# A change to a kernel

A Trainium2 kernel in raw Bass. Each change is traced through the code before it is run; then its result is given, and at the end why.

## The inputs

From the reference program:

~~~python
kernel_name = 'mk_gnn_preln_d2_gnn_r32_a006a5'
~~~

The reference program's inputs, by name, type and shape:

~~~text
x: float32 [3125, 64]
src: int32 [103125]
dst: int32 [103125]
edge_attr_32: float32 [103125, 32]
L0_gnn_W_att: float32 [4, 64, 64]
L0_gnn_a_src: float32 [4, 64]
L0_gnn_a_dst: float32 [4, 64]
L0_gnn_W_g: float32 [64, 64]
L0_gnn_b_g: float32 [64]
L0_gnn_W_w: float32 [128, 64]
L0_gnn_b_w: float32 [64]
L1_gnn_W1: float32 [5, 64, 128]
L1_gnn_b1: float32 [5, 128]
L1_gnn_W2: float32 [5, 128, 64]
L1_gnn_b2: float32 [5, 64]
L1_gnn_We1: float32 [5, 32, 64]
L1_gnn_be1: float32 [5, 64]
L1_gnn_We2: float32 [5, 64, 64]
L1_gnn_be2: float32 [5, 64]
L1_gnn_res_w: float32 [5]
L1_gnn_dot_scale: float32 [5]
L1_gnn_ln_g: float32 [5, 64]
L1_gnn_ln_b: float32 [5, 64]
~~~

## The kernel

This version passes the check below. Parts that the changes do not touch are left out, as marked.

~~~python
from contextlib import ExitStack
import numpy as np
import concourse.bass as bass
from concourse import mybir
from concourse.alu_op_type import AluOpType as ALU
ACT = mybir.ActivationFunctionType
AX = mybir.AxisListType
F32 = mybir.dt.float32
BF16 = mybir.dt.bfloat16
F16 = mybir.dt.float16
I32 = mybir.dt.int32
P = 128
N, F, E, ED = 3125, 64, 103125, 32
H, L = 4, 5
F2 = 2 * F
K = 8
SL = 4
T = -(-E // (P * K)) * K
EP = P * T
CH = T // K
# ... lines 21 to 27 stand in the diff
NJ = 25
NQ = N // NJ
GJ = 5
NG = NJ // GJ
# ... lines 32 to 53 left out
class Steps:
    def __init__(self, eng, sem, base=0):
        self.eng, self.sem, self.base, self.n = eng, sem, base, 0
    def done(self, ins):
        self.n += 1
        ins.then_inc(self.sem, 1)
        return self.n
    def wait(self, n):
        self.eng.wait_ge(self.sem, self.base + n)
    def then(self, ins):
        self.wait(self.done(ins))
def build(nc, x, src, dst, attr, W_att, a_src, a_dst, W_g, b_g, W_w, b_w, W1, b1, W2, b2, We1, be1, We2, be2,
          res_w, dot_scale, ln_g, ln_b, out):
    ctx = ExitStack()
    with ctx:
        def sb(name, shape, dt=F32):
            return ctx.enter_context(nc.sbuf_tensor(name, shape, dt))
        def sem(name):
            return ctx.enter_context(nc.semaphore(name))
        def dram(name, shape, dt=F32):
            return nc.dram_tensor(name, shape, dt, kind="Internal").ap()
        attr_last = dram("attr_last", (T, ED))
        table1 = dram("table1", (N, W1R))
        table2 = dram("table2", (N, W2R))
        tableh = dram("tableh", (N, F))
        rows1 = dram("rows1", (EP + 1, F))
        rows2 = dram("rows2", (EP + 1, WG))
# ... lines 81 to 86 stand in the diff
        dst_f = sb("dst_f", [P, T])
        mask = sb("mask", [P, T])
        penalty = sb("penalty", [P, 3 * T + 1])
        pen = penalty[:, 0:T + 1]
        pen_first = penalty[:, T + 1:2 * T + 1]
        pen_last = penalty[:, 2 * T + 1:]
        parts = penalty[0:NQ, 0:NJ * 3 * F // 2].bitcast(BF16)\
            .rearrange("q (j a f) -> q j a f", j=NJ, a=3)
        es_w = sb("es_w", [P, T, H])
# ... lines 96 to 99 left out
        sm_a = union[:, 0:T * H].rearrange("p (t h) -> p t h", h=H)
        sm_b = union[:, T * H:2 * T * H].rearrange("p (t h) -> p t h", h=H)
        d25 = union[:, 2 * T * H:2 * T * H + T]
        drem = union[:, 2 * T * H + T:2 * T * H + 2 * T]
        reached = union[:, 2 * T * H:2 * T * H + H * P].rearrange("p (h n) -> p h n", h=H)
        zeros = union[:, 0:T * H // 2]
# ... lines 106 to 133 left out
        after = 2 * K * WG
        rest2 = stage[0:NQ, after + T * H:after + T * H + NJ * F].rearrange("q (j f) -> q j f", j=NJ)
        highest = stage[:, after:after + T * H].rearrange("p (t h) -> p t h", h=H)
        from_right = gring[:, 0:T * H].rearrange("p (t h) -> p t h", h=H)
        used = [0]
# ... lines 139 to 145 stand in the diff
        cat2 = gring[0:NQ, 0:2 * GJ * (H + 1) * F].rearrange("q (b k w) -> q b k w", b=2, k=GJ)
        aT = gring[:, 2 * GJ * (H + 1) * F:2 * GJ * (H + 1) * F + 6 * NQ].rearrange("p (b c q) -> p b c q", b=2, c=3)
        msgg = part(K * F).rearrange("p (k f) -> p k f", k=K)
        yp = part(GJ * NQ).rearrange("p (k n) -> p k n", k=GJ)
        z = part(GJ * NQ).rearrange("p (k n) -> p k n", k=GJ)
        cur_n = part(CN)
        cur = part(CP)
        hsb = part(NJ * F)[0:NQ, :].rearrange("q (j f) -> q j f", j=NJ)
# ... lines 154 to 160 left out
        ident = sb("ident", [P, P])
# ... lines 162 to 205 left out
        psum = ctx.enter_context(nc.psum_tensor("psum", [P, 8, 512], F32))
# ... lines 207 to 209 left out
        attr_padded, ed_zeroed = sem("attr_padded"), sem("ed_zeroed")
# ... lines 211 to 213 left out
        h0_ready, h0_T, h0_Tsb, es_ps, es_sb, t1_out = (sem(n) for n in (
            "h0_ready", "h0_T", "h0_Tsb", "es_ps", "es_sb", "t1_out"))
# ... lines 216 to 220 left out
        crossq_ready, cross_T, cross_sb = sem("crossq_ready"), sem("cross_T"), sem("cross_sb")
        slots_ready, ed_scattered, ed0_in, edx_in = sem("slots_ready"), sem("ed_scattered"), sem("ed0_in"), sem("edx_in")
        agg_in = [sem(f"agg_in{g}") for g in range(NG)]
        c1_ready, c1_used, t2_ready, t2h_ready, t2_out = (sem(n) for n in (
            "c1_ready", "c1_used", "t2_ready", "t2h_ready", "t2_out"))
# ... lines 226 to 234 left out
        cur_n_ready, cur_ready, z_sb = sem("cur_n_ready"), sem("cur_ready"), sem("z_sb")
        xT_ps, xT_sb, y_ps, y_sb, h_ps, h_sb, table_out = (sem(n) for n in (
# ... lines 237 to 242 stand in the diff
        cg_ready, cg_used = sem("cg_ready"), sem("cg_used")
        src_cols_set, src_T_ps, src_T_sb, pe_src_out = (sem(n) for n in (
# ... lines 245 to 249 left out
        found1_ps, found1_sb, hot1_done, parts1_ready, dst_used = (sem(n) for n in (
            "found1_ps", "found1_sb", "hot1_done", "parts1_ready", "dst_used"))
        hot_done, parts_ready, be_steps = sem("hot_done"), sem("parts_ready"), sem("be_steps")
        out_ready, out_done = sem("out_ready"), sem("out_done")
        def chunk_rows(rows, c, width):
            return rows[0:EP, :].rearrange("(p t) w -> p t w", p=P)[:, bass.ds(c * K, K), 0:width]
        def node_rows(table):
            return table.rearrange("(q j) w -> q j w", j=NJ)
# ... lines 258 to 261 left out
        def _(sp):
# ... lines 263 to 273 left out
            for g in range(NG):
                sp.wait_ge(es_sb, 2 * g + 2)
                sp.dma_start(node_rows(table1)[:, grp(g), :], t1[:, grp(g), :]).then_inc(t1_out, 16)
# ... lines 277 to 286 left out
            sp.dma_start(attr_last[LAST:T, :].rearrange("(a b) d -> a (b d)", a=rows), zeros[0:rows, 0:pad // rows * ED])\
                .then_inc(ed_zeroed, 16)
            sp.dma_start(attr_last[0:LAST, :], attr[(P - 1) * T:E, :]).then_inc(attr_padded, 16)
# ... lines 290 to 306 left out
            sp.dma_start(pe_src[P:, :], src_T[0:PE_COLS - P, 1, :]).then_inc(pe_src_out, 16)
            def load_src(c, s, m):
# ... lines 309 to 318 stand in the diff
                sp.sem_inc(run1_free, 1)
# ... lines 320 to 327 stand in the diff
            for c in range(FULL, CH):
# ... lines 329 to 335 stand in the diff
                    sp.wait_ge(t2h_ready, 1)
# ... lines 337 to 339 left out
            sp.dma_start(sm_a, ed_edges[0:EP, :].rearrange("(p t) h -> p t h", p=P)).then_inc(edx_in, 16)
# ... lines 341 to 347 stand in the diff
                sp.sem_inc(run2_free, 1)
            sp.sem_inc(run2_free, 2)
# ... lines 350 to 354 left out
            sp.sem_inc(rows2_all, 1)
# ... lines 356 to 359 left out
            for q in range(4):
                col = C_E1 + (q // 2) * P + (q % 2) * F
                loads.append((pack[q * ED:(q + 1) * ED, :, CN + col:CN + col + F], We1.rearrange("l a d -> a l d")))
# ... lines 363 to 366 left out
            assert len(loads) == N_PACK
# ... lines 368 to 379 stand in the diff
                sp.wait_ge(rowsg_out, (l * CH + c + 1) * 16)
                sp.sem_inc(rung_free, 1)
# ... lines 382 to 385 left out
            def edge_loads(l, more):
# ... lines 387 to 417 stand in the diff
                store_table(l + 1)
# ... lines 419 to 423 left out
        def _(pool):
            def settle():
                pool.sem_inc(passed[0], 1)
            pool.memset(src_i[:, :], 0).then_inc(pads_set, 1)
            pool.memset(dst_i[:, :], 4095).then_inc(pads_set, 1)
            pool.memset(ident[:, :], 0.0).then_inc(consts_set, 1)
# ... lines 430 to 433 left out
            pool.affine_select(out=ident[:, :], in_=ident[:, :], compare_op=ALU.not_equal, fill=1.0, base=0,
                               pattern=[[-1, P]], channel_multiplier=1).then_inc(consts_set, 1)
            pool.affine_select(out=below[:, :], in_=below[:, :], compare_op=ALU.is_gt, fill=0.0, base=0,
                               pattern=[[-1, P]], channel_multiplier=1).then_inc(consts_set, 1)
            pool.affine_select(out=above[:, :], in_=above[:, :], compare_op=ALU.is_gt, fill=0.0, base=0,
                               pattern=[[1, P]], channel_multiplier=-1).then_inc(consts_set, 1)
            pool.iota(q25[:, :], [[NJ, NQ]], base=0, channel_multiplier=0,
                      allow_small_or_imprecise_dtypes=True).then_inc(consts_set, 1)
            pool.iota(jcol[:, :], [[1, NJ]], base=0, channel_multiplier=0,
                      allow_small_or_imprecise_dtypes=True).then_inc(consts_set, 1)
            pool.iota(bound[:, :], [[T, P]], base=T, channel_multiplier=0,
                      allow_small_or_imprecise_dtypes=True).then_inc(consts_set, 1)
            pool.iota(spare[:, :], [[1, NJ]], base=EP, channel_multiplier=NJ,
# ... lines 447 to 456 left out
            pool.iota(node_id[:, :, :], [[1, NJ], [0, P]], base=-MID, channel_multiplier=NJ,
                      allow_small_or_imprecise_dtypes=True).then_inc(consts_set, 1)
# ... lines 459 to 469 stand in the diff
                for c in range(FULL, CH):
                    gather_chunk(idx_ready, base + (c + 1), table, ring, ready, c % SL, on_pe)
            def gather_nodes(rows, to, arrived):
                for j in range(NJ):
                    pool.indirect_dma_start(to[:, j, :], None, rows,
                                            bass.IndirectOffsetOnAxis(ap=last_i[:, j:j + 1], axis=0))\
                        .then_inc(arrived[j // GJ], 16)
            pool.wait_ge(t1_out, NG * 16)
            gather_pass(idx1, 0, table1, gather1, g1_ready, ON_PE1)
# ... lines 479 to 481 left out
            settle()
# ... lines 483 to 485 left out
            settle()
            for j in range(NJ):
                pool.indirect_dma_start(ed_edges, bass.IndirectOffsetOnAxis(ap=slot_i[:, j:j + 1], axis=0),
                                        ed_sb[:, j, :], None).then_inc(ed_scattered, 16)
            pool.indirect_dma_start(ed0[:, :], None, ed_nodes,
                                    bass.IndirectOffsetOnAxis(ap=dst_i[:, 0:1], axis=0)).then_inc(ed0_in, 16)
# ... lines 492 to 505 left out
        def es_group(act, copy, g):
# ... lines 507 to 511 left out
            copy(t1[:, grp(g), F:F + H], scores[:, :, 0:H]).then_inc(es_sb, 1)
            copy(ed_sb[:, grp(g), :], scores[:, :, H:2 * H]).then_inc(es_sb, 1)
        @block.scalar
        def _(act):
            copy = nc.scalar.copy
            def settle():
                act.sem_inc(passed[2], 1)
# ... lines 519 to 521 left out
            copy(wattT[:, :, :], psum[0:F, 0, 0:H * F].rearrange("p (h i) -> p h i", h=H)).then_inc(v_Tsb, 1)
            act.wait_ge(v_ps, 1)
            copy(vvec[:, :], psum[0:F, 1, 0:2 * H]).then_inc(v_sb, 1)
            act.wait_ge(consts_set, N_CONSTS)
            for g in range(NG):
                act.wait_ge(ln_var, g + 1)
                ln_sqrt(g).then_inc(ln_std, 1)
                if g:
                    es_group(act, copy, g - 1)
            es_group(act, copy, NG - 1)
            copy(t2[:, :, F:2 * F], t1[:, :, 0:F]).then_inc(t2h_ready, 1)
            act.wait_ge(src_T_ps, 1)
            copy(src_T[:, 0, :], psum[:, 6, 0:P])
            copy(src_T[0:PE_COLS - P, 1, :], psum[0:PE_COLS - P, 6, P:2 * P]).then_inc(src_T_sb, 1)
            act.wait_ge(weights_in, N_WEIGHTS * 16)
            act.wait_ge(consts_set, N_CONSTS)
# ... lines 538 to 547 stand in the diff
                    found1_copy(i * SL + s, s)
            for c in range(FULL, CH):
                found1_copy(c, c % SL)
            for j in range(NJ):
                act.wait_ge(cross_T, j + 1)
                copy(cross[:, j, :], psum[:, 2 + j % 2, 0:NQ]).then_inc(cross_sb, 1)
# ... lines 554 to 560 stand in the diff
                for k in range(ON_ACT):
                    for h in range(H):
                        weight = es_w[:, bass.ds(c * K + k, 1), h]
# ... lines 564 to 566 left out
                copy(gather2[:, s, K - m:, 0:2 * F], psum[:, 2 + s % 2, 0:m * 2 * F].rearrange("p (m w) -> p m w", w=2 * F))\
                    .then_inc(found2_sb, 1)
                act.wait_ge(found2_sb, c + 3)
                settle()
                copy(msg2[:, s % 2, :, 0:F], gather2[:, s, :, 0:F]).then_inc(hopcopy, 1)
            act.wait_ge(w_ready, 1)
            act.wait_ge(parts2_ready, 1)
            act.sem_inc(found2_sb, 2)
# ... lines 575 to 579 left out
            for j in range(NJ + 1):
                if j < NJ:
                    act.wait_ge(aT_ps, j + 1)
                    copy(aT[:, j % 2, 0:2, :], psum[:, 5, 0:2 * P].rearrange("p (c q) -> p c q", c=2)[:, :, 0:NQ])
                    copy(aT[0:F, j % 2, 2, :], psum[0:F, 5, 2 * P:2 * P + NQ]).then_inc(aT_sb, 1)
# ... lines 585 to 593 left out
            def node_weights(l):
                copy(cur_n[:, :], pack[:, bass.ds(l, 1), 0:CN].rearrange("p a c -> p (a c)")).then_inc(cur_n_ready, 1)
            def edge_weights(l):
                copy(cur[:, 0:CE], pack[:, bass.ds(l, 1), CN:].rearrange("p a c -> p (a c)")).then_inc(cur_ready, 1)
                copy(cur_be[:, :], be_parts[:, bass.ds(l, 1), :].rearrange("p a f -> p (a f)")).then_inc(cur_ready, 1)
# ... lines 599 to 602 left out
            def copy_xT(l, g):
                act.wait_ge(xT_ps, l * NG + (g + 1))
                copy(hT[:, :, :], psum[0:F, 0:2, :].rearrange("p b n -> p (b n)")[:, 0:GJ * P]
                     .rearrange("p (k n) -> p k n", n=P)[:, :, 0:NQ]).then_inc(xT_sb, 1)
            def biased(l, g):
                act.wait_ge(y_ps, l * NG + (g + 1))
                y = psum[:, 2:4, :].rearrange("p b n -> p (b n)")[:, 0:GJ * P]\
# ... lines 610 to 618 stand in the diff
                        .then_inc(ye_sb, 1)
# ... lines 620 to 640 stand in the diff
            def node_acts(l, more):
                if more:
                    act.wait_ge(e_ready, l * CH + CH)
                    settle()
# ... lines 645 to 653 left out
                if more:
                    act.wait_ge(h_ps, l * NG + 2 * NG)
                    settle()
# ... lines 657 to 673 left out
        def _(pe):
            mm = nc.tensor.matmul
            def settle():
                pe.sem_inc(passed[1], 1)
            pe.wait_ge(consts_set, N_CONSTS)
            pe.wait_ge(att_in, 48)
            for h in range(H):
                ins = nc.tensor.transpose(psum[0:F, 0, h * F:(h + 1) * F], watt[:, h, :], ident[0:F, 0:F])
            ins.then_inc(v_T, 1)
            pe.wait_ge(v_Tsb, 1)
            for a in range(2):
                for h in range(H):
                    ins = mm(psum[0:F, 1, a * H + h:a * H + h + 1], wattT[:, h, :], avec[:, a, h:h + 1],
                             start=True, stop=True)
            ins.then_inc(v_ps, 1)
            def transpose_group(x_tile, bank, signal):
                for k in range(GJ):
                    ins = nc.tensor.transpose(psum[0:F, bank + k // 4, (k % 4) * P:(k % 4) * P + NQ],
                                              x_tile[:, k, :], ident[0:NQ, 0:NQ])
                ins.then_inc(signal, 1)
            for g in range(NG):
# ... lines 695 to 701 left out
                for k in range(GJ):
                    ins = mm(psum[0:NQ, 1, 64 + k * 2 * H:64 + (k + 1) * 2 * H], hT[:, k, :], vvec[:, :],
                             start=True, stop=True)
                ins.then_inc(es_ps, 1)
            pe.wait_ge(diag_ready, 1)
            for a in range(2):
                ins = mm(psum[:, 0, a * P:(a + 1) * P], ones[:, :], diag[:, a, :], start=True, stop=True)
            ins.then_inc(bc_ready, 1)
            pe.wait_ge(src_cols_set, 1)
            nc.tensor.transpose(psum[:, 6, 0:P], src_cols[:, 0:P], ident[:, :])
# ... lines 712 to 727 stand in the diff
                for k in range(K):
                    ins = mm(degree, hot_q[:, s % 2, k, :], hot_j[:, s % 2, k, :], start=False, stop=False)
                ins.then_inc(hot_used, 1)
            pe.sem_inc(hot_used, 2)
            pe.wait_ge(parts1_ready, 1)
# ... lines 733 to 743 stand in the diff
            mm(psum[0:NQ, 4, 0:1], above[0:NQ, 0:NQ], incl[:, NJ - 1:NJ], start=True, stop=True).then_inc(rowoff_ps, 1)
            pe.wait_ge(crossq_ready, 1)
            for j in range(NJ):
                if j >= 2:
                    pe.wait_ge(cross_sb, j - 1)
                nc.tensor.transpose(psum[:, 2 + j % 2, 0:NQ], crossq[:, j, :], ident[0:NQ, 0:NQ]).then_inc(cross_T, 1)
            def tails_group(g, tail, ready, used, base):
                if g >= 3:
                    pe.wait_ge(used, base + (g - 2))
                    settle()
                for k in range(GJ):
                    ins = mm(psum[0:NQ, 4 + g % 3, k * F:(k + 1) * F], cross[:, g * GJ + k, :], tail,
                             start=True, stop=True)
                ins.then_inc(ready, 1)
            def tails(tail, ready, used, base):
                for g in range(NG):
                    tails_group(g, tail, ready, used, base)
# ... lines 761 to 764 left out
            pe.wait_ge(cross_sb, NJ)
# ... lines 766 to 776 stand in the diff
                            for part in range(3):
                                ins = mm(o, hot[:, b, j, m, :], of[:, j, part, 0:F],
                                         start=(j == 0 and part == 0), stop=(j == NJ - 1 and part == 2))
                ins.then_inc(found2_ps, 1)
# ... lines 781 to 789 stand in the diff
            tail2 = run2[:, (CH - 1) % 2, K - 1, :]
# ... lines 791 to 796 left out
            for i in range(NJ + 2):
                if i < NJ:
# ... lines 799 to 804 left out
                    for c in range(3):
                        w = P if c < 2 else F
                        ins = nc.tensor.transpose(psum[0:w, 5, c * P:c * P + NQ],
                                                  cat2[:, i // GJ % 2, i % GJ, c * P:c * P + w], ident[0:NQ, 0:NQ])
                    ins.then_inc(aT_ps, 1)
                if i >= 2:
# ... lines 811 to 817 left out
                    ins = mm(o, catT[:, :], ww_sb[:, :], start=False, stop=True)
                    if k == GJ - 1:
                        ins.then_inc(x1_ps, 1)
# ... lines 821 to 830 left out
            def node_mlp(l, tail):
                pe.wait_ge(cur_n_ready, l + 1)
                settle()
                transpose_x(l, 0)
                for g in range(NG):
                    pe.wait_ge(xT_sb, l * NG + (g + 1))
                    settle()
                    for k in range(GJ):
                        ins = mm(psum[:, 2 + k // 4, (k % 4) * P:(k % 4) * P + NQ], cur_n[0:F, C_W1:C_W1 + F2], hT[:, k, :],
                                 start=True, stop=True)
                    ins.then_inc(y_ps, 1)
# ... lines 842 to 848 left out
                    settle()
                    for k in range(GJ):
                        ins = mm(psum[0:NQ, 7, k * F:(k + 1) * F], yp[:, k, :], cur_n[:, C_W2:C_W2 + F], start=True, stop=True)
                    ins.then_inc(h_ps, 1)
# ... lines 853 to 877 stand in the diff
                                         start=(j == 0 and part == 0), stop=(j == NJ - 1 and part == 2))
                    ins.then_inc(found_ps, 1)
                def second_half(c, b):
                    pe.wait_ge(ye_sb, (l * CH + c + 1) * 2)
                    settle()
                    mm(psum[:, 2 + b, :], ones16[:, :], cur_be[:, :].unsqueeze(1).to_broadcast([96, K, F]),
                       start=True, stop=False, skip_group_check=True)
                    for u in range(4):
                        o = psum[:, 2 + b, u * P:(u + 1) * P]
                        mm(o, act_p[:, b, u * P:(u + 1) * P], cur[:, C_E2:C_E2 + P], start=False, stop=False, skip_group_check=True)
                        ins = mm(o, act_n[:, b, u * P:(u + 1) * P], cur[:, C_E2N:C_E2N + P], start=False,
# ... lines 889 to 914 stand in the diff
            tail_g = run1[:, (CH - 1) % SL, K - 1, :]
# ... lines 916 to 924 left out
        def _(dve):
# ... lines 926 to 980 left out
            ts(diag[:, 1, :], ident[:, :], dst_f[:, 0:1], None, ALU.mult).then_inc(diag_ready, 1)
# ... lines 982 to 987 left out
            dve.sem_inc(dst_used, 1)
# ... lines 989 to 992 left out
            tt(parts1[:, :, 2, :], rest1[:, :, :], parts1[:, :, 1, :], ALU.subtract).then_inc(parts1_ready, 1)
# ... lines 994 to 1004 left out
            def one_hot(b, s, m, j0, j1):
                shape = [NQ, j1 - j0, m, P]
                return tt(hot[:, b, j0:j1, 0:m, :], src_row[:, s, 0:m, :].unsqueeze(1).to_broadcast(shape),
                          node_id[:, j0:j1, :].unsqueeze(2).to_broadcast(shape), ALU.is_equal)
            def running_sums(to, c, rows, steps, n, between):
                prev = run1[:, (to - 1) % SL, K - 1, :]
                for k in range(K):
                    stt(run1[:, to, k, :], prev, mask[:, bass.ds(c * K + k, 1)], rows[:, k, :], ALU.mult, ALU.add)\
                        .then_inc(steps, 1)
                    prev = run1[:, to, k, :]
# ... lines 1015 to 1021 stand in the diff
                def between(k):
                    if k == 0:
                        dve.wait_ge(hot_used, c + 1)
                        tt(hot_q[:, s % 2, :, :], d25[:, bass.ds(c * K, K)].unsqueeze(2).to_broadcast([P, K, NQ]),
                           q25[:, :].unsqueeze(1).to_broadcast([P, K, NQ]), ALU.is_equal)
                    if k == 1:
                        tt(hot_j[:, s % 2, :, :], drem[:, bass.ds(c * K, K)].unsqueeze(2).to_broadcast([P, K, NJ]),
                           jcol[:, :].unsqueeze(1).to_broadcast([P, K, NJ]), ALU.is_equal).then_inc(hot_ready, 1)
                        nc.vector.tensor_copy(es_w[:, bass.ds(c * K, K), :], gather1[:, s, :, F:F + H]).then_inc(es_done, 1)
# ... lines 1031 to 1037 stand in the diff
                        nc.vector.tensor_copy(idx[:, s, :], src_i[:, bass.ds((c + SL) * K, K)]).then_inc(idx1, 1)
                running_sums(s, c, gather1[:, s, :, 0:F], hop_steps, c * K, between)
            dve.wait_ge(ed_zeroed, 96)
            for c in range(2):
                dve.wait_ge(src_in[c], 16)
                one_hot(c, c, ON_PE1[c], 0, NJ).then_inc(hot1_done, 1)
# ... lines 1044 to 1121 left out
            for c in range(2):
                dve.wait_ge(src_in[c], passes(c) * 16 + 16)
                one_hot(c, c, ON_PE2[c], 0, NJ).then_inc(hot2_done, 1)
            dve.wait_ge(w_ready, 1)
            def weigh(c, s, k):
                return tt(msg2[:, s % 2, k, F:WG].rearrange("p (h w) -> p h w", h=H),
                          gather2[:, s, k, F:W2R].unsqueeze(1).to_broadcast([P, H, WH]),
                          es_w[:, bass.ds(c * K + k, 1), :].rearrange("p a h -> p (a h)").unsqueeze(2)
# ... lines 1130 to 1136 stand in the diff
                prev = run2[:, (s - 1) % 2, K - 1, :]
                for k in range(K):
                    stt(run2[:, s % 2, k, :], prev, mask[:, bass.ds(c * K + k, 1)], msg2[:, s % 2, k, :],
                        ALU.mult, ALU.add).then_inc(gat_steps, 1)
                    prev = run2[:, s % 2, k, :]
# ... lines 1142 to 1148 stand in the diff
                        if k == ON_ACT:
                            dve.wait_ge(g2_ready[s1], n1 * (16 * (K - m1)))
                        if k == K - m1:
                            dve.wait_ge(found2_sb, c + 4)
                        weigh(c + 1, s1, k).then_inc(msg_steps, 1)
                    if more and k == K - 1:
                        nc.vector.tensor_copy(idx[:, s, :], src_i[:, bass.ds((c + SL) * K, K)]).then_inc(idx2, 1)
                    dve.wait_ge(gat_steps, (c + 2) * K + (k + 1))
            dve.sem_inc(gat_steps, 2 * K)
            dve.wait_ge(g2_ready[0], 16 * (K - ON_PE2[0]))
            dve.wait_ge(found2_sb, 3)
            for k in range(ON_ACT, K):
# ... lines 1161 to 1197 left out
            dve.sem_inc(edge_steps, 2 * (K + 1))
# ... lines 1199 to 1201 left out
            def first_one_hots(l):
                for c in range(2):
                    dve.wait_ge(src_in[c], l * (passes(c) * 16) + (2 * passes(c) + 1) * 16)
                    one_hot(c, c, ON_PE[c], 0, NJ).then_inc(hot_done, 1)
# ... lines 1206 to 1208 left out
            def add_b2(l, g):
                dve.wait_ge(h_ps, l * NG + (g + 1))
                tt(hsb[:, grp(g), :], psum[0:NQ, 7, 0:GJ * F].rearrange("q (k f) -> q k f", f=F),
                   b2_rows[:, bass.ds(l, 1), :].to_broadcast([NQ, GJ, F]), ALU.add).then_inc(h_sb, 1)
# ... lines 1213 to 1218 left out
            def edge_sums(l, gs):
                gs.then(nc.vector.tensor_copy(cur_ln[:, :], lnp[:, bass.ds(l, 1), :].rearrange("q a c -> q (a c)")))
                gs.then(tt(cur_ln[:, 2 * F:2 * F + 1], cur_ln[:, 2 * F:2 * F + 1], cur_ln[:, 2 * F + 1:2 * F + 2], ALU.mult))
# ... lines 1222 to 1228 stand in the diff
                    tt(msgg[:, :, :], psum[:, 2 + b, :].rearrange("p (k f) -> p k f", f=F), gatherg[:, s, :, :],
                       ALU.mult).then_inc(edge_steps, 1)
                    dve.wait_ge(rung_free, l * CH + c + 1)
                    dve.wait_ge(edge_steps, done + 1)
                    def between(k):
                        if k == 0 and more:
                            nc.vector.tensor_copy(idx[:, s, :], src_i[:, bass.ds((c + SL) * K, K)]).then_inc(idxg, 1)
# ... lines 1236 to 1242 stand in the diff
                with dve.Fori(0, LOOPS) as i:
                    for s in range(SL):
# ... lines 1245 to 1336 left out
~~~

## The check

Each version is built for the chip and then run in the instruction-level simulator with its race detector on. The run must end, and the outputs must be finite and agree with the reference within bounds. A version can fail by a data race, a semaphore race, a deadlock, NaN or inf, wrong values, a read of memory that it has not written, or a refusal by the build. The simulator fills memory that was never written with NaN and refuses most reads of bytes that still belong to an earlier tile.

## Change 1, to the kernel above

~~~diff
--- before.py
+++ after.py
@@ -21,7 +21,7 @@
 LOOPS = CH // SL - 1
 FULL = LOOPS * SL
 LAST = E - (P - 1) * T
-ON_PE1, ON_PE2, ON_PE = (2, 1), (1, 1), (2, 1)
+ON_PE1, ON_PE2, ON_PE = (2, 1, 2, 1), (1, 1, 1, 1), (2, 2, 2, 1)
 ON_ACT = 4
 KPE = 2
 PE_COLS = CH * KPE
@@ -81,6 +81,7 @@
         rowsg = dram("rowsg", (EP + 1, F))
         ed_nodes = dram("ed_nodes", (N, H))
         ed_edges = dram("ed_edges", (EP + N, H))
+        attr_rows = dram("attr_rows", (CH, P, K * ED))
         pe_src = dram("pe_src", (PE_COLS, P), F16)
         src_i = sb("src_i", [P, T], I32)
         dst_i = sb("dst_i", [P, T], I32)
@@ -139,7 +140,7 @@
         def part(width):
             used[0] += width
             return stage[:, used[0] - width:used[0]]
-        attr_nat = part(SL * K * ED).rearrange("p (s d) -> p s d", s=SL)
+        attr_in_sb = part(SL * K * ED).rearrange("p (s d) -> p s d", s=SL)
         attr_T = part(2 * K * ED).rearrange("p (b d) -> p b d", b=2)
         act_p = part(8 * P).rearrange("p (b n) -> p b n", b=2)
         act_n = part(8 * P).rearrange("p (b n) -> p b n", b=2)
@@ -237,6 +238,7 @@
             "xT_ps", "xT_sb", "y_ps", "y_sb", "h_ps", "h_sb", "table_out"))
         idxg, gg_ready = sem("idxg"), [sem(f"gg_ready{s}") for s in range(SL)]
         attr_in = [sem(f"attr_in{s}") for s in range(SL)]
+        at_out = sem("at_out")
         at_ps, at_sb, ye_ps, ye_sb, e_ready, edge_steps = (sem(n) for n in (
             "at_ps", "at_sb", "ye_ps", "ye_sb", "e_ready", "edge_steps"))
         rung_free, rowsg_out, rowsg_all = sem("rung_free"), sem("rowsg_out"), sem("rowsg_all")
@@ -309,10 +311,20 @@
                 of = pe_src[bass.ds(c * KPE + (KPE - m), m), :].rearrange("m e -> (m e)")
                 sp.dma_start(src_row[:, s, 0:m, :].rearrange("q m e -> q (m e)"), of.partition_broadcast(NQ))\
                     .then_inc(src_in[s], 16)
+            def load_attr(c, s):
+                to = attr_in_sb[:, s, :].rearrange("p (k d) -> p k d", d=ED)
+                most = attr[0:(P - 1) * T, :].rearrange("(p t) d -> p t d", p=P - 1)[:, bass.ds(c * K, K), :]
+                sp.dma_start(to[0:P - 1, :, :], most).then_inc(attr_in[s], 16)
+                last_rows = attr_last[bass.ds(c * K, K), :].rearrange("(p k) d -> p k d", p=1)
+                sp.dma_start(to[P - 1:P, :, :], last_rows).then_inc(attr_in[s], 16)
             def store1(c, s, more):
+                sp.wait_ge(at_sb, c + 3)
+                sp.dma_start(attr_rows[bass.ds(c, 1), :, :].rearrange("a p d -> p (a d)"), attr_T[:, s % 2, :])\
+                    .then_inc(at_out, 16)
                 if more:
+                    load_attr(c + SL, s)
                     sp.wait_ge(hot1_done, c + 1)
-                    load_src(c + SL, s, ON_PE1[s % 2])
+                    load_src(c + SL, s, ON_PE1[s])
                 sp.wait_ge(hop_steps, (c + 1) * K)
                 sp.dma_start(chunk_rows(rows1, c, F), run1[:, s, :, :]).then_inc(rows1_out, 16)
                 sp.wait_ge(rows1_out, (c + 1) * 16)
@@ -320,8 +332,13 @@
             sp.sem_inc(run1_free, SL)
             sp.wait_ge(pe_src_out, 32)
             sp.wait_ge(dst_used, 1)
+            sp.wait_ge(t1_out, NG * 16)
+            sp.wait_ge(parts1_ready, 1)
+            sp.wait_ge(t2h_ready, 1)
+            sp.wait_ge(attr_padded, 16)
             for c in range(SL):
-                load_src(c, c, ON_PE1[c % 2])
+                load_attr(c, c)
+                load_src(c, c, ON_PE1[c])
             with sp.Fori(0, LOOPS) as i:
                 for s in range(SL):
                     store1(i * SL + s, s, True)
@@ -329,7 +346,7 @@
                 store1(c, c % SL, c + SL < CH)
             sp.sem_inc(rows1_all, 1)
             for c in range(SL):
-                load_src(c, c, ON_PE2[c % 2])
+                load_src(c, c, ON_PE2[c])
             for g in range(NG):
                 sp.wait_ge(t2_ready, g + 1)
                 if g == 0:
@@ -341,7 +358,7 @@
             def store2(c, s, more):
                 if more:
                     sp.wait_ge(hot2_done, c + 1)
-                    load_src(c + SL, s, ON_PE2[s % 2])
+                    load_src(c + SL, s, ON_PE2[s])
                 sp.wait_ge(gat_steps, (c + 3) * K)
                 sp.dma_start(chunk_rows(rows2, c, WG), run2[:, s % 2, :, :]).then_inc(rows2_out, 16)
                 sp.wait_ge(rows2_out, (c + 1) * 16)
@@ -368,12 +385,9 @@
             with nc.allow_non_contiguous_dma(reason="bias vectors"):
                 for to, of in loads:
                     sp.dma_start(to, of).then_inc(pack_in, 16)
-            def load_attr(c, s):
-                to = attr_nat[:, s, :].rearrange("p (k d) -> p k d", d=ED)
-                most = attr[0:(P - 1) * T, :].rearrange("(p t) d -> p t d", p=P - 1)[:, bass.ds(c * K, K), :]
-                sp.dma_start(to[0:P - 1, :, :], most).then_inc(attr_in[s], 16)
-                last_rows = attr_last[bass.ds(c * K, K), :].rearrange("(p k) d -> p k d", p=1)
-                sp.dma_start(to[P - 1:P, :, :], last_rows).then_inc(attr_in[s], 16)
+            def load_rows(c, s):
+                sp.dma_start(attr_in_sb[:, s, :], attr_rows[bass.ds(c, 1), :, :].rearrange("a p d -> p (a d)"))\
+                    .then_inc(attr_in[s], 16)
             def store_g(l, c, s):
                 sp.wait_ge(edge_steps, 2 * (K + 1) + (l * CH + c + 1) * (K + 1))
                 sp.dma_start(chunk_rows(rowsg, c, F), run1[:, s, :, :]).then_inc(rowsg_out, 16)
@@ -387,31 +401,31 @@
                 with sp.Fori(0, LOOPS) as i:
                     for s in range(SL):
                         c = i * SL + s
-                        sp.wait_ge(at_ps, l * CH + c + 1)
-                        load_attr(c + SL, s)
+                        sp.wait_ge(ye_ps, l * CH + c + 1)
+                        load_rows(c + SL, s)
                         sp.wait_ge(hot_done, l * CH + c + 1)
-                        load_src(c + SL, s, ON_PE[s % 2])
+                        load_src(c + SL, s, ON_PE[s])
                         store_g(l, c, s)
                 for c in range(FULL, CH):
                     if c + SL < CH:
-                        sp.wait_ge(at_ps, l * CH + (c + 1))
-                        load_attr(c + SL, c % SL)
+                        sp.wait_ge(ye_ps, l * CH + (c + 1))
+                        load_rows(c + SL, c % SL)
                         sp.wait_ge(hot_done, l * CH + (c + 1))
-                        load_src(c + SL, c % SL, ON_PE[c % 2])
+                        load_src(c + SL, c % SL, ON_PE[c % SL])
                     if c == CH - 1 and more:
                         sp.wait_ge(hot_done, l * CH + CH)
-                        sp.wait_ge(at_ps, l * CH + CH)
+                        sp.wait_ge(ye_ps, l * CH + CH)
                         for n in range(SL):
-                            load_src(n, n, ON_PE[n % 2])
-                            load_attr(n, n)
+                            load_src(n, n, ON_PE[n])
+                            load_rows(n, n)
                     store_g(l, c, c % SL)
                 sp.sem_inc(rowsg_all, 1)
             sp.sem_inc(rung_free, SL)
-            sp.wait_ge(attr_padded, 16)
+            sp.wait_ge(at_out, (CH + 2) * 16)
             sp.wait_ge(x_ready, NG)
             for c in range(SL):
-                load_src(c, c, ON_PE[c % 2])
-                load_attr(c, c)
+                load_src(c, c, ON_PE[c])
+                load_rows(c, c)
             store_table(0)
             with sp.Fori(0, L - 1) as l:
                 edge_loads(l, True)
@@ -459,11 +473,11 @@
             def gather_chunk(idx_ready, n, table, ring, ready, s, on_pe):
                 pool.wait_ge(idx_ready, n)
                 settle()
-                for k in range(K - on_pe[s % 2]):
+                for k in range(K - on_pe[s]):
                     pool.indirect_dma_start(ring[:, s, k, :], None, table,
                                             bass.IndirectOffsetOnAxis(ap=idx[:, s, k:k + 1], axis=0))\
                         .then_inc(ready[s], 16)
-            def gather_pass(idx_ready, base, table, ring, ready, on_pe=(0, 0)):
+            def gather_pass(idx_ready, base, table, ring, ready, on_pe):
                 with pool.Fori(0, LOOPS) as i:
                     for s in range(SL):
                         gather_chunk(idx_ready, base + i * SL + (s + 1), table, ring, ready, s, on_pe)
@@ -538,10 +552,15 @@
             nc.scalar.activation(cat_s[0:F, 0:1], ident[0:F, 0:1], ACT.Copy, scale=0.0, bias=1.0 / H).then_inc(packed, 1)
             nc.scalar.activation(cat_s[F:P, 0:1], ident[F:P, 0:1], ACT.Copy, scale=0.0, bias=1.0).then_inc(packed, 1)
             def found1_copy(c, s):
-                m = ON_PE1[s % 2]
+                m = ON_PE1[s]
                 act.wait_ge(found1_ps, c + 1)
                 copy(gather1[:, s, K - m:, :], psum[:, 4 + s % 2, 0:m * W1R].rearrange("p (m w) -> p m w", w=W1R))\
                     .then_inc(found1_sb, 1)
+                act.wait_ge(at_ps, c + 1)
+                act.wait_ge(at_out, (c + 1) * 16)
+                copy(attr_T[:, s % 2, :], psum[:, 2 + s % 2, 0:K * ED]).then_inc(at_sb, 1)
+            act.sem_inc(at_sb, 2)
+            act.sem_inc(at_out, 32)
             act.sem_inc(found1_sb, 2)
             with act.Fori(0, LOOPS) as i:
                 for s in range(SL):
@@ -554,7 +573,7 @@
             act.wait_ge(w_arg, 1)
             nc.scalar.activation(es_w[:, :, :], es_w[:, :, :], ACT.Exp).then_inc(w_ready, 1)
             def messages(c, s, n):
-                m = ON_PE2[s % 2]
+                m = ON_PE2[s]
                 act.wait_ge(g2_ready[s], n * (16 * (K - m)))
                 act.wait_ge(gat_steps, (c + 1) * K)
                 settle()
@@ -610,9 +629,6 @@
                     .rearrange("p (k n) -> p k n", n=P)[:, :, 0:NQ]
                 nc.scalar.activation(z[:, :, :], y, ACT.Identity, bias=cur_n[:, C_B1:C_B1 + 1]).then_inc(z_sb, 1)
             def edge_acts(l):
-                def attr_copy(c, b):
-                    act.wait_ge(at_ps, l * CH + c + 1)
-                    copy(attr_T[:, b, :], psum[:, 5 + b, 0:256]).then_inc(at_sb, 1)
                 def relu_edges(c, b):
                     act.wait_ge(ye_ps, l * CH + c + 1)
                     nc.scalar.activation(act_p[:, b, :], psum[:, b, :], ACT.Relu, bias=cur[:, C_BE1:C_BE1 + 1])\
@@ -620,21 +636,16 @@
                     nc.scalar.activation(act_n[:, b, :], psum[:, b, :], ACT.Relu, bias=cur[:, C_BE1N:C_BE1N + 1],
                                          scale=-1.0).then_inc(ye_sb, 1)
                 def found_copy(c, s):
-                    m = ON_PE[s % 2]
+                    m = ON_PE[s]
                     act.wait_ge(found_ps, l * CH + c + 1)
                     copy(gatherg[:, s, K - m:, :], psum[:, 4 + 3 * (s % 2), 0:m * F].rearrange("p (m f) -> p m f", f=F))\
                         .then_inc(found_sb, 1)
-                attr_copy(0, 0)
-                attr_copy(1, 1)
                 relu_edges(0, 0)
                 with act.Fori(0, LOOPS) as i:
                     for s in range(SL):
-                        attr_copy(i * SL + (s + 2), s % 2)
                         relu_edges(i * SL + (s + 1), (s + 1) % 2)
                         found_copy(i * SL + s, s)
                 for c in range(FULL, CH):
-                    if c + 2 < CH:
-                        attr_copy(c + 2, c % 2)
                     if c + 1 < CH:
                         relu_edges(c + 1, (c + 1) % 2)
                     found_copy(c, c % SL)
@@ -712,16 +723,25 @@
             nc.tensor.transpose(psum[0:PE_COLS - P, 6, P:2 * P], src_cols[:, P:], ident[:, :]).then_inc(src_T_ps, 1)
             degree = psum[0:NQ, 7, 0:NJ]
             mm(degree, zero16[:, :], zero16[:, 0:NJ], start=True, stop=False)
-            def look_up1(c, b):
+            def look_up1(c, s):
                 pe.wait_ge(hot1_done, c + 1)
                 pe.wait_ge(found1_sb, c + 1)
                 settle()
-                for m in range(ON_PE1[b]):
+                b = s % 2
+                for m in range(ON_PE1[s]):
                     for j in range(NJ):
                         for part in range(3):
                             ins = mm(psum[:, 4 + b, m * W1R:(m + 1) * W1R], hot[:, b, j, m, :], parts1[:, j, part, :],
                                      start=(j == 0 and part == 0), stop=(j == NJ - 1 and part == 2))
                 ins.then_inc(found1_ps, 1)
+            def transpose_attr(c, s, n):
+                pe.wait_ge(attr_in[s], n * 32)
+                pe.wait_ge(at_sb, c + 1)
+                settle()
+                for u in range(2):
+                    ins = nc.tensor.transpose(psum[:, 2 + s % 2, u * P:(u + 1) * P],
+                                              attr_in_sb[:, s, u * P:(u + 1) * P], ident[:, :])
+                ins.then_inc(at_ps, 1)
             def degrees(c, s):
                 pe.wait_ge(hot_ready, c + 1)
                 settle()
@@ -733,11 +753,13 @@
             look_up1(0, 0)
             with pe.Fori(0, LOOPS) as i:
                 for s in range(SL):
-                    look_up1(i * SL + (s + 1), (s + 1) % 2)
+                    look_up1(i * SL + (s + 1), (s + 1) % SL)
+                    transpose_attr(i * SL + s, s, i + 1)
                     degrees(i * SL + s, s)
             for c in range(FULL, CH):
                 if c + 1 < CH:
-                    look_up1(c + 1, (c + 1) % 2)
+                    look_up1(c + 1, (c + 1) % SL)
+                transpose_attr(c, c % SL, c // SL + 1)
                 degrees(c, c % SL)
             mm(degree, zero16[:, :], zero16[:, 0:NJ], start=False, stop=True).then_inc(deg_ready, 1)
             pe.wait_ge(rowtot, 1)
@@ -766,11 +788,12 @@
             pe.wait_ge(hop_steps, CH * K)
             settle()
             tails(run1[:, (CH - 1) % SL, K - 1, :], c1_ready, c1_used, 0)
-            def look_up2(c, b):
+            def look_up2(c, s):
                 pe.wait_ge(hot2_done, c + 1)
                 pe.wait_ge(found2_sb, c + 1)
                 settle()
-                for m in range(ON_PE2[b]):
+                b = s % 2
+                for m in range(ON_PE2[s]):
                     for half, of in enumerate((parts, parts1)):
                         o = psum[:, 2 + b, (2 * m + half) * F:(2 * m + half + 1) * F]
                         for j in range(NJ):
@@ -781,9 +804,9 @@
             pe.wait_ge(parts2_ready, 1)
             with pe.Fori(0, LOOPS) as i:
                 for s in range(SL):
-                    look_up2(i * SL + s, s % 2)
+                    look_up2(i * SL + s, s)
             for c in range(FULL, CH):
-                look_up2(c, c % 2)
+                look_up2(c, c % SL)
             pe.wait_ge(gat_steps, (CH + 2) * K)
             settle()
             pe.wait_ge(weights_in, N_WEIGHTS * 16)
@@ -853,25 +876,20 @@
             def arrivals(s):
                 return len(range(s, CH, SL))
             def edge_products(l):
-                def transpose_attr(c, s, n):
-                    pe.wait_ge(attr_in[s], n * 32)
+                def first_half(c, s, n):
+                    pe.wait_ge(attr_in[s], n * 16)
                     settle()
-                    for u in range(2):
-                        ins = nc.tensor.transpose(psum[:, 5 + s % 2, u * P:(u + 1) * P],
-                                                  attr_nat[:, s, u * P:(u + 1) * P], ident[:, :])
-                    ins.then_inc(at_ps, 1)
-                def first_half(c, b):
-                    pe.wait_ge(at_sb, l * CH + c + 1)
-                    settle()
+                    b = s % 2
                     for u in range(4):
                         ins = mm(psum[:, b, u * P:(u + 1) * P], cur[:, C_E1 + (u % 2) * P:C_E1 + (u % 2 + 1) * P],
-                                 attr_T[:, b, (u // 2) * P:(u // 2 + 1) * P], start=True, stop=True)
+                                 attr_in_sb[:, s, (u // 2) * P:(u // 2 + 1) * P], start=True, stop=True)
                     ins.then_inc(ye_ps, 1)
-                def look_up(c, b):
+                def look_up(c, s):
                     pe.wait_ge(hot_done, l * CH + c + 1)
                     pe.wait_ge(edge_steps, (l * CH + c) * (K + 1) + 1)
                     settle()
-                    for m in range(ON_PE[b]):
+                    b = s % 2
+                    for m in range(ON_PE[s]):
                         for j in range(NJ):
                             for part in range(3):
                                 ins = mm(psum[:, 4 + 3 * b, m * F:(m + 1) * F], hot[:, b, j, m, :], parts[:, j, part, :],
@@ -889,26 +907,21 @@
                                  stop=(u == 3), skip_group_check=True)
                     ins.then_inc(e_ready, 1)
                 pe.wait_ge(cur_ready, l * 4 + 4)
-                transpose_attr(0, 0, l * arrivals(0) + 1)
-                transpose_attr(1, 1, l * arrivals(1) + 1)
-                first_half(0, 0)
+                first_half(0, 0, l * arrivals(0) + (2 * arrivals(0) + 1))
                 pe.wait_ge(parts_ready, l + 1)
                 settle()
                 with pe.Fori(0, LOOPS) as i:
                     for s in range(SL):
                         c = i * SL + s
-                        s2 = (s + 2) % SL
-                        transpose_attr(c + 2, s2, l * arrivals(s2) + i + (1 + (s + 2) // SL))
-                        first_half(c + 1, (s + 1) % 2)
-                        look_up(c, s % 2)
+                        s1 = (s + 1) % SL
+                        first_half(c + 1, s1, l * arrivals(s1) + i + (1 + (s + 1) // SL + 2 * arrivals(s1)))
+                        look_up(c, s)
                         second_half(c, s % 2)
                 for c in range(FULL, CH):
-                    if c + 2 < CH:
-                        s2 = (c + 2) % SL
-                        transpose_attr(c + 2, s2, l * arrivals(s2) + ((c + 2) // SL + 1))
                     if c + 1 < CH:
-                        first_half(c + 1, (c + 1) % 2)
-                    look_up(c, c % 2)
+                        s1 = (c + 1) % SL
+                        first_half(c + 1, s1, l * arrivals(s1) + ((c + 1) // SL + 1 + 2 * arrivals(s1)))
+                    look_up(c, c % SL)
                     second_half(c, c % 2)
                 pe.wait_ge(edge_steps, 2 * (K + 1) + (l + 1) * (CH * (K + 1)))
                 settle()
@@ -1015,7 +1028,7 @@
                     between(k)
                     dve.wait_ge(steps, n + (k + 1))
             def hop_chunk(c, s, n, more, n2):
-                m, s2 = ON_PE1[s % 2], (s + 2) % SL
+                m, s2 = ON_PE1[s], (s + 2) % SL
                 dve.wait_ge(g1_ready[s], n * (16 * (K - m)))
                 dve.wait_ge(found1_sb, c + 3)
                 dve.wait_ge(run1_free, c + 1)
@@ -1031,7 +1044,7 @@
                     if n2 is not None and k >= 2:
                         if k == 2:
                             dve.wait_ge(src_in[s2], n2 * 16)
-                        piece = one_hot(s % 2, s2, m, NJ * (k - 2) // (K - 2), NJ * (k - 1) // (K - 2))
+                        piece = one_hot(s % 2, s2, ON_PE1[s2], NJ * (k - 2) // (K - 2), NJ * (k - 1) // (K - 2))
                         if k == K - 1:
                             piece.then_inc(hot1_done, 1)
                     if more and k == K - 1:
@@ -1130,7 +1143,7 @@
                           .to_broadcast([P, H, WH]), ALU.mult)
             ON_DVE = K - ON_ACT
             def gat_chunk(c, s, n1, more, n2):
-                s1, s2, m1 = (s + 1) % SL, (s + 2) % SL, ON_PE2[(s + 1) % 2]
+                s1, s2, m1 = (s + 1) % SL, (s + 2) % SL, ON_PE2[(s + 1) % SL]
                 dve.wait_ge(hopcopy, c + 1)
                 dve.wait_ge(run2_free, c + 1)
                 dve.wait_ge(msg_steps, (c + 1) * ON_DVE)
@@ -1142,7 +1155,7 @@
                     if n2 is not None and k < ON_ACT:
                         if k == 0:
                             dve.wait_ge(src_in[s2], (passes(s2) + n2) * 16)
-                        piece = one_hot(s % 2, s2, ON_PE2[s % 2], NJ * k // ON_ACT, NJ * (k + 1) // ON_ACT)
+                        piece = one_hot(s % 2, s2, ON_PE2[s2], NJ * k // ON_ACT, NJ * (k + 1) // ON_ACT)
                         if k == ON_ACT - 1:
                             piece.then_inc(hot2_done, 1)
                     if n1 is not None and k >= ON_ACT:
@@ -1222,7 +1235,7 @@
                 dve.sem_inc(passed[3], 1)
                 def edge_chunk(c, s, n, more, n2):
                     done = 2 * (K + 1) + (l * CH + c) * (K + 1)
-                    b, m, s2 = s % 2, ON_PE[s % 2], (s + 2) % SL
+                    b, m, s2 = s % 2, ON_PE[s], (s + 2) % SL
                     dve.wait_ge(e_ready, l * CH + c + 1)
                     dve.wait_ge(found_sb, l * CH + c + 1)
                     dve.wait_ge(gg_ready[s], n * (16 * (K - m)))
@@ -1236,7 +1249,7 @@
                         if n2 is not None:
                             if k == 0:
                                 dve.wait_ge(src_in[s2], n2 * 16)
-                            piece = one_hot(b, s2, m, NJ * k // K, NJ * (k + 1) // K)
+                            piece = one_hot(b, s2, ON_PE[s2], NJ * k // K, NJ * (k + 1) // K)
                             if k == K - 1:
                                 piece.then_inc(hot_done, 1)
                     running_sums(s, c, msgg, edge_steps, done + 1, between)
~~~

### Trace

**Step 1. Hunks in order.**
- ON_PE1, ON_PE2 and ON_PE become four-slot tuples.
- DRAM `attr_rows` (CH, P, 256) is new.
- `attr_nat` is renamed `attr_in_sb`; its place in `stage` is the same.
- Semaphore `at_out` is new.
- SP: `load_attr` moves to pass 1. `store1` stores `attr_T` to `attr_rows`. There are new waits before the first loads, and `load_rows` serves the edge layers.
- Pool: gather counts are indexed by slot.
- ACT: `found1_copy` also copies banks 2/3 to `attr_T`. The edge `attr_copy` goes away.
- PE: `transpose_attr` moves to pass 1 with banks 2/3. `first_half` reads `attr_in_sb`. Look-ups take the slot.
- DVE: m and the one-hot widths go by slot.

**Step 2. Sizes.** E / 1024 is 100.7, so T = 808, CH = 101, LOOPS = 24 and FULL = 96. The tail is c = 96..100. Slot 0 has 26 arrivals; the others have 25.

**Step 3. Slot-indexed counts.** Could a column be left to nobody? For slot 2 in pass 1, Pool gathers `K - on_pe[s]` = 6 columns, and `found1_copy` fills `K - m:` with m = 2. `look_up1(c + 1, (c + 1) % SL)` multiplies two, and DVE waits for `n * (16 * 6)`. The one-hot for c+2 is built in hop c with `ON_PE1[s2]`, as wide as its load. For edge slot 1, m is 2 everywhere: `load_src`, `look_up`, `found_copy`, `edge_chunk`, and `ON_PE[c]` in `first_one_hots`. `gat_chunk` takes `ON_PE2[(s + 1) % SL]`. The counts agree.

**Step 4. `attr_in` counts.** In pass 1 each load adds 32, and PE waits `n * 32` with n = c//4 + 1. The pass leaves 2·arrivals units of 16. In the edge layers, layer 0 chunk 0 waits 2·26 + 1 = 53 units. The loop with i = 0, s = 3 asks slot 0 for 0 + 1 + 1 + 52 = 54, its second edge load. The tail chunk 100 asks 100//4 + 1 + 52 = 78 = 52 + 26. Layer l adds l·26. The refill waits `ye_ps` c + 1, so the matmuls reading that slot are done. These close.

**Step 5. Deadlock in pass 1?** SP `store1(c)` waits `at_sb` c + 3, meaning copy c. Copy c needs `at_ps` c + 1. PE's `transpose_attr(c)` follows `look_up1(c + 1)`, which needs `hot1_done` c + 2, given by hop c - 1. It also needs `attr_in` from `store1(c - 4)`. Copy c further needs stores through c - 2, and the `attr_T` store of `store1(c - 2)` needs hop c - 3 at most. Every dependence points backwards. The entry waits on `t1_out`, `parts1_ready`, `t2h_ready` and `attr_padded` name work from before pass 1. No cycle appears.

**Step 6. `at_ps` and `at_sb`.** PE waits `at_sb` c + 1; with the seed of 2 that means copies 0..c-2. For c = 2, bank 2 is rewritten after copy 0. The refill of `attr_in_sb` slot s waits `at_sb` c + 3, after copy c and so after transpose c. Both close.

**Step 7. `at_out`.** The seed is `act.sem_inc(at_out, 32)`. ACT waits `(c + 1) * 16` before overwriting `attr_T[:, s % 2, :]`, intended to mean stores 0..c-2 have finished. For c = 2 the wait is 48: seed 32 plus store 0's 16. Can store 1 be in flight then? Store 1 is issued after `at_sb` 4, meaning copy 1, which waited `at_out` >= 32, the seed alone. Between the two issues SP waits `hop_steps` and `rows1_out`, but never `at_out`. So stores 0 and 1 may both be incrementing this one semaphore while ACT waits for 48.

**Step 8. Does the `rows1_out` wait close it?** The rows1 store is issued after store 0 on the same SP queue, and SP awaits it before store 1. The Trainium skill, on DMA, makes a semaphore increment a strongly ordered write landing after earlier writes of that same SDMA engine. With 128 partitions on both transfers, all 16 engines would serve both. That protects the data on silicon in practice, but the same material says completion is not FIFO per issuing engine, and that two DMAs in flight sharing a semaphore let a wait pass on the later one's increments. No semaphore edge runs from store 0's completion to store 1's issue. The code elsewhere keeps such streams apart: `attr_in[s]`, `src_in[s]`, `agg_in[g]`, and `rows1_out` awaited after every store.

A middle trip, c = 50: the wait is 816 = 32 + 49·16, for stores 0..48, while store 49 may already be adding. The last, c = 100: 1616 asks for stores 0..98, with store 99 possibly issued. The wait can be met by different increments on every trip from c = 2.

**Step 9. Banks 2/3 after pass 1.** Chunk 100 has s = 0, so its transpose is in bank 2 and ACT reads it after `at_ps` 101. PE then finishes `degrees`, and after `crossq_ready` writes `psum[:, 2 + j % 2, 0:NQ]` with j = 0: bank 2 again. The guard `cross_sb` begins only at j = 2. DVE's last hop waits `found1_sb` 103, which precedes the attr copy of chunk 100. `at_sb` 103 is awaited only by SP's `store1(100)`. No printed line orders that ACT read before PE's bank-2 write. The lines forming `crossq` are left out, so an ordering through them cannot be excluded.

**Step 10. `attr_T` after pass 1.** Stores 99 and 100 have no `at_out` wait before SP's `(CH + 2) * 16` ahead of the edge layers. Whether `msg2` overlays these `stage` columns is in left-out lines.

**Step 11. Edge phase.** `load_rows` follows `at_out` 103·16, a full total that only all 101 stores reach, so every `attr_rows` row is written. `first_half` reads transposed rows of `attr_in_sb`, shape [P, 128] per half, as `attr_T` was. The values agree.

**Step 12. Weighing.** Arithmetic, counts and progress hold. The fault met first is `at_out`: from chunk 2 on, one semaphore counts two stores not ordered by any wait on it, so ACT's threshold can be met by the later store. The bank 2 overlap comes at the end of pass 1 and is the second candidate, a data race. The forecast is a semaphore race. The doubt is whether same-queue order through `rows1_out` is accepted as ordering the two stores.

Verdict before the run: it fails with a semaphore race (chance of passing: 27 in 100).

### Result

The version failed with a data race.

~~~text
PsumBankConflict: PSUM bank conflict (core 0): PE WRITE(psum) and the earlier Activation READ(psum) both use PSUM bank 2, partitions 0-31, and nothing orders them: the earlier instruction is Activation instruction #229 and engine PE is only synchronized with Activation instructions through #228.
Prior Instruction I-2091 : ACT TensorCopy wait:S[at_out]>=1616 out=[dt.float32@stage_set+1024:[[10368, 128], [1, 256]]] in=[dt.float32@psum_set+1024:[[4096, 128], [1, 256]]]  update:S[at_sb]++1
Current Instruction I-4573 :  PE Matmult wait:S[crossq_ready]>=1 out=[dt.float32@psum_set+1024:[[4096, 128], [1, 125]]] in=[dt.float32@ident_set:[[128, 125], [1, 125]], dt.float32@union_set:[[8100, 125], [1, 128]]] start_tensor_calc=True stop_tensor_calc=True is_transpose=True tile_size=(128, 128) tile_position=(0, 0)  update:S[cross_T]++1
~~~

## Trying a fix

Step 9 found this. ACT #229 is chunk 100's attr copy, as 1616 = 101·16 shows, and its `at_sb` increment is unawaited when the PE transpose for j = 0 writes bank 2. PE needs `at_sb` at `CH + 2`; step 10's unawaited stores, the same slip, need an SP wait.

~~~diff
--- before.py
+++ after.py
@@ -345,4 +345,5 @@
             for c in range(FULL, CH):
                 store1(c, c % SL, c + SL < CH)
+            sp.wait_ge(at_out, (CH + 2) * 16)
             sp.sem_inc(rows1_all, 1)
             for c in range(SL):
@@ -765,4 +766,5 @@
             pe.wait_ge(rowtot, 1)
             mm(psum[0:NQ, 4, 0:1], above[0:NQ, 0:NQ], incl[:, NJ - 1:NJ], start=True, stop=True).then_inc(rowoff_ps, 1)
+            pe.wait_ge(at_sb, CH + 2)
             pe.wait_ge(crossq_ready, 1)
             for j in range(NJ):
~~~

`at_sb` ends at 2 + 101 = 103, so the new PE wait covers the last reads of banks 2 and 3. `at_out` ends at 1648, so SP leaves pass 1 with every `attr_T` store landed. Neither wait needs later work, so no deadlock should arise. The run got as far as the wait for 1616 without a semaphore complaint, which speaks for the shared `at_out`. The edge phase has not been reached, and a fault there could still show. Chance of passing: 80 in 100.

The patched version passed the check.

The pass confirms that the wait for `at_sb` at 103 cures the bank 2 fault; the patched version was not run on a chip. The SP wait was not tested alone and is not shown to be needed: the full `rows1_out` waits already imply that stores 99 and 100 landed, and "need" guessed at step 10's left-out layout. Nor was the increment wholly "unawaited": SP awaits it through `sp.wait_ge(at_sb, c + 3)`, PE did not.

## Why change 1 failed

The rule that decides is in the Trainium skill on PSUM: two engines that touch one bank and quadrant must be ordered. In the kernel before the change, pass 1 put no attribute transposes in banks 2/3; they used banks 5/6 in the edge layers, so this pair did not exist. A chip does not arbitrate: overlapping accesses raise `PSUM_COLLISION` and can return wrong reads.

The trace in hindsight. Steps 7, 8 and 12 went wrong. Step 8 concludes that the wait "can be met by different increments on every trip". Lines that step 8 described close it: SP issues store c of `attr_T`, then the `rows1` store, and runs `sp.wait_ge(rows1_out, (c + 1) * 16)` before the next. Both transfers have 128 partitions outermost, so each uses all 16 engines. The Trainium skill's DMA text says that each engine's semaphore write lands after every earlier write from that engine. A full `rows1_out` therefore implies that store c's `at_out` increments have landed, and the later increments are ordered after those that ACT's wait counted. Step 8 stated this rule and then allowed it only "in practice"; the warning about completion that is not FIFO concerns a later DMA on fewer engines. The same argument settles the completion of stores 99 and 100, which step 10 left open. The patched version keeps the increments and ACT's waits on `at_out` unchanged, and passes.

Step 9 named the exact pair and the missing wait, but step 12 ranked it as the second candidate.

To carry over. When a copy out of PSUM is added to a pass, check that the next access to that bank by another engine is ordered after the last copy, by a wait of its own or through other engines' waits. A signal sent before that copy does not order it. Before calling a shared DMA semaphore unordered, check whether a full wait on a later DMA on the same queue and over the same engines already orders the increments.
